# A change to a kernel

A Trainium2 kernel in raw Bass for eight cores. Each change is traced through the code before it is run; then its result is given, and at the end why.

## The inputs

The reference program's inputs, by name, type and shape, before any split over the cores:

~~~text
x: float32 [32, 256, 256]
ctx_1024: float32 [32, 256, 256]
itok_BxS2_4_31999: int32 [32, 256]
ctxb_2048x64: float32 [32, 256, 64]
L0_xattn_A: float32 [64, 64]
L0_xattn_Bmat: float32 [256, 64]
L0_xattn_Cmat: float32 [64, 256]
L0_xattn_W_in: float32 [256, 256]
L0_xattn_b_in: float32 [256]
L0_xattn_W_qkv: float32 [768, 256]
L0_xattn_b_qkv: float32 [768]
L0_xattn_W_o: float32 [256, 256]
L0_xattn_b_o: float32 [256]
L0_xattn_W_prog: float32 [256, 64]
L0_xattn_b_prog: float32 [256]
L0_xattn_g1: float32 [256]
L0_xattn_beta1: float32 [256]
L0_xattn_g2: float32 [256]
L0_xattn_beta2: float32 [256]
~~~

## The kernel

This version passes the check below. Parts that the changes do not touch are left out, as marked.

~~~python
from contextlib import ExitStack
import concourse.bass as bass
from concourse import mybir
F32 = mybir.dt.float32
F32R = mybir.dt.float32r
ALU = mybir.AluOpType
ACT = mybir.ActivationFunctionType
AX = mybir.AxisListType
P = 128
EPS = 1e-5
CORES = 8
def xattn_seq_kernel(nc, x, ctx_in, probs, A, Bmat, Cmat, W_in, b_in, W_qkv, b_qkv, W_o, b_o,
                     W_prog, b_prog, g1, beta1, g2, beta2, out):
    B, T, H = x.shape
    S = A.shape[0]
    PR = probs.shape[2]
    HD = 32
    NH = H // HD
    NG = H // P
    NJ = P // HD
    NC = T // P
    MR = 3 * HD
    SCALE = float(HD) ** -0.5
    TQ = P // B
    TO = P // B
    NK = T // TO
    HV = HD + 1
    NS = 3
    STACK = 16 * 3
    VECS, WEIGHTS, ROWS = 8, 6, 4
    assert TO == 32 and 2 * S == P
    stack = ExitStack()
    with stack:
        def sb(name, shape, dt=F32):
            return stack.enter_context(nc.sbuf_tensor(name, shape, dt))
        def sem(name):
            return stack.enter_context(nc.semaphore(name))
        def sems(name, n):
            return [sem(f"{name}{i}") for i in range(n)]
# ... lines 40 to 44 left out
        wkv_lo = sb("wkv_lo", [P, NG, 2 * H], F32R)
        woT = sb("woT", [P, NG, H])
        wu = sb("wu", [P, NG, S])
        aT2 = sb("aT2", [P, S])
        c2 = sb("c2", [P, H])
        vecs = sb("vecs", [P, 5, NG])
        bqk_perm = sb("bqk_perm", [P, 4])
# ... lines 52 to 60 left out
        prob_part = sb("prob_part", [P, PR])
        prob_meanT = sb("prob_meanT", [PR, B, TO])
        x_in = sb("x_in", [P, B, NC, H])
        c_in = sb("c_in", [P, B, NC, H])
# ... lines 65 to 76 left out
        neg_max = sb("neg_max", [P, NG, NC, MR + NH])
        first_probs = sb("first_probs", [P, 2 * NG, NJ, TO])
        probs_exp = [sb(f"probs_exp{i}", [P, 2 * NG, NJ, T]) for i in range(B)]
        resid = sb("resid", [P, NK, H])
        rinv = sb("rinv", [P, NH])
        o_sb = sb("o_sb", [P, NH, HD])
        oT_first = sb("oT_first", [P, NG, P])
        oT_pair = [sb(f"oT_pair{i}", [P, NG, 2, B, TO]) for i in range(2)]
        stat2 = sb("stat2", [P, 6])
        mv2 = sb("mv2", [P, 2])
# ... lines 87 to 89 left out
        xn2T = sb("xn2T", [P, NG, P])
        out_sb = sb("out_sb", [P, 2, H])
        yu = sb("yu", [P, NK, B, TO])
        def in_probs(i, rows, first, width):
            return probs_exp[i][0:rows].rearrange("p n j t -> p (n j t)")[:, first:first + width]
        wqkv_nat = in_probs(B - 1, P, 0, 6 * H).rearrange("p (r h) -> p r h", h=H)
        wT = in_probs(B - 1, P, 6 * H, NG * 3 * H).rearrange("p (k c) -> p k c", k=NG)
        prob_in = in_probs(B - 1, P, 12 * H, T // TQ * PR)
        wo_nat = in_probs(B - 2, P, 0, NG * H).rearrange("p (r h) -> p r h", h=H)
        win_nat = in_probs(B - 2, P, NG * H, NG * H).rearrange("p (r h) -> p r h", h=H)
        bmat = in_probs(B - 2, P, 2 * NG * H, NG * S).rearrange("p (r s) -> p r s", s=S)
        a_twice = in_probs(B - 2, S, 5 * H, P)
        wprog_nat = in_probs(B - 2, P, 6 * H, NG * PR).rearrange("p (r s) -> p r s", s=PR)
        wprogT = in_probs(B - 2, PR, 7 * H, H)
        wu_raw = in_probs(B - 2, P, 8 * H, NG * S).rearrange("p (k s) -> p k s", k=NG)
        unit = [stack.enter_context(nc.psum_tensor(f"unit{i}", [P, NJ, T], F32)) for i in range(NS)]
        bank = [stack.enter_context(nc.psum_tensor(f"bank{i}", [P, 2, T], F32)) for i in range(2)]
        flat0 = bank[0][:].rearrange("p a b -> p (a b)")
        values_v = flat0[:, 0:NH * HV].rearrange("p (h d) -> p h d", d=HV)
        pair_v = [values_v, unit[0][:, 2:4].rearrange("p a b -> p (a b)")[:, 0:NH * HV]
                  .rearrange("p (h d) -> p h d", d=HV)]
        u_bank = bank[1][S:P, 1, 0:P]
        turn_bank = bank[1][:, 0, :].rearrange("p (g t) -> p g t", g=NG)
        y_bank = [bank[1][:, 1, :]] + [unit[2][:, 2, :]] * (NK - 1)
        z_bank = unit[0][0:S, 0, 0:B]
        out_bank = [unit[1][:, 2 * i, :] for i in range(2)]
        first_maxT = flat0[:, NH * HV:NH * HV + P]
        first_bank = bank[1][:].rearrange("p a (m t) -> p (a m) t", t=TO)
        clock_bank = unit[2][0:S, 0:2].rearrange("p a b -> p (a b)")
        weights_in = sem("weights_in")
        wqkv_in = sem("wqkv_in")
        norm_in = sem("norm_in")
        vecs_in = sem("vecs_in")
        rows_in = sem("rows_in")
        resid_in = sem("resid_in")
        wkv_ready = sem("wkv_ready")
        wq_ready = sem("wq_ready")
        indicators = sem("indicators")
        bias_psum = sem("bias_psum")
        bias_ready = sem("bias_ready")
        consts_pool = sem("consts_pool")
        consts_dve = sem("consts_dve")
        weights_turned = sem("weights_turned")
        weights_taken = sem("weights_taken")
# ... lines 134 to 175 left out
        o_done = sem("o_done")
        oT_psum = sem("oT_psum")
        oT_done = sem("oT_done")
        y_psum = sem("y_psum")
        x1_done = sem("x1_done")
        dve_stat2 = sem("dve_stat2")
        dve_mv2 = sem("dve_mv2")
        stats2_done = sem("stats2_done")
        pool_pow2 = sem("pool_pow2")
        norm2_done = sem("norm2_done")
        base_done = sem("base_done")
        x2T_psum = sem("x2T_psum")
        x2T_done = sem("x2T_done")
        u_psum = sem("u_psum")
        u_done = sem("u_done")
        out_psum = sem("out_psum")
        out_done = sem("out_done")
        stored = sems("stored", 2)
        z_ready = sem("z_ready")
        y_ready = sem("y_ready")
        def wait(eng, s, value):
            if value > 0:
                eng.wait_ge(s, value)
        uses = []
        for s in range(B):
            uses += [("maxima", s - 1, 1)] if 0 < s < B - 1 else []
            uses += [("scores", s, 0), ("scores", s, 1)]
            uses += [("logits", s - 1, 2), ("logits", s - 1, 3)] if s else []
            uses += [("maxima", s, 0)] if s < B - 1 else []
            uses += [("scores", s, 2), ("scores", s, 3)]
            uses += [("logits", s, 0), ("logits", s, 1)]
        uses += [("logits", B - 1, 2), ("logits", B - 1, 3)]
        def unit_of(what, b, n):
            if what == "maxima" and b == B - 1:
                what, n = "scores", 2 + n
            elif (what, b, n) == ("maxima", B - 2, 1):
                return bank[1]
            return unit[uses.index((what, b, n)) % NS]
        def score_block(b, n):
            return divmod(n, 2) if b < B - 1 else (n % 2, n // 2)
        def x_bank(b):
            return bank[b % 2][:] if b else unit[1][:, 0:2]
        def maxima_spread(b, g):
            return (q_stack[b % NS][MR:MR + NH, :, g],
                    unit_of("maxima", b, g)[MR:MR + NH, 0:1, :].broadcast_to([NH, NJ, T]))
        def first_spread(b, g):
            return (q_stack[b % NS][MR:MR + NH, :, g, 0:TO],
                    first_maxT[MR:MR + NH, 0:TO].unsqueeze(1).broadcast_to([NH, NJ, TO]))
        last_parts = [(slice(0, H // 2), out_bank[(NK - 1) % 2][:, 0:H // 2]), (slice(H // 2, H), turn_bank[:, 0])]
        block = stack.enter_context(nc.Block())
        @block.sync
        def _(sp):
            sp.dma_start(wqkv_nat, W_qkv.rearrange("(r p) h -> p r h", p=P)).then_inc(wqkv_in, 16)
            for n, v in enumerate((g1, beta1)):
                sp.dma_start(vecs[:, n, :], v.rearrange("(g p) -> p g", p=P), allow_slow_non_contiguous=True)\
                    .then_inc(norm_in, 16)
            def load_xc(b):
                sp.dma_start(x_in[:, b], x[b].rearrange("(c p) h -> p c h", p=P)).then_inc(xc_in[b], 16)
                sp.dma_start(c_in[:, b], ctx_in[b].rearrange("(c p) h -> p c h", p=P)).then_inc(xc_in[b], 16)
            def load_small(loads, done):
                for dst, src in loads:
                    sp.dma_start(dst, src, allow_slow_non_contiguous=True).then_inc(done, 16)
            load_xc(1)
            bqk_by_head = b_qkv[0:2 * H].rearrange("(g j d) -> j d g", j=NJ, d=HD)
            vec_loads = [(vecs[:, 2 + n, :], v.rearrange("(g p) -> p g", p=P)) for n, v in enumerate((g2, beta2, b_in))]
            vec_loads += [(bqk_perm[j:P:NJ, :], bqk_by_head[j]) for j in range(NJ)]
            vec_loads += [(bv_nat[:], b_qkv[2 * H:3 * H].rearrange("(g p) -> p g", p=P))]
# ... lines 243 to 256 left out
            row_loads = [
                (bo_row[:], b_o.rearrange("(a h) -> a h", a=1).broadcast_to([P, H])),
                (bprog_row[:], b_prog.rearrange("(a h) -> a h", a=1).broadcast_to([P, H])),
                (c2[0:S, :], Cmat), (c2[S:P, :], Cmat),
            ]
            assert len(row_loads) == ROWS
            def stack_part(b, dst, src, rows, done):
                for r in rows:
                    sp.dma_start(dst[b % NS][HD * r:HD * r + HD].bitcast(F32).rearrange("p j g t -> p j (g t)"),
                                 src[b % 2][:].bitcast(F32).rearrange("p g t -> p (g t)")).then_inc(done[b], 16)
            for b in range(B):
                wait(sp, logit_psum, 4 * (b - NS + 1))
                sp.wait_ge(k_high, b + 1)
                stack_part(b, k_stack, k_hi, (0, 1), k_stacked)
# ... lines 271 to 278 left out
                if b == 1:
                    for i in range(B):
                        sp.dma_start(resid[TO * i:TO * i + TO], x[i].rearrange("(k t) h -> t k h", t=TO))\
                            .then_inc(resid_in, 16)
            for k in range(NK):
                sp.wait_ge(out_done, k + 1 + (k == NK - 1))
                sp.dma_start(out[:, TO * k:TO * k + TO], out_sb[:, k % 2]).then_inc(stored[k % 2], 16)
            for n in range(2):
                sp.wait_ge(stored[n], 16 * (NK // 2))
        @block.gpsimd
        def _(pool):
            pool.memset(ident[:], 0.0).then_inc(consts_pool, 1)
            pool.memset(sel_batch[:], 1.0 / T).then_inc(consts_pool, 1)
            pool.wait_ge(consts_pool, 2)
            pool.affine_select(out=ident[:], in_=ident[:], compare_op=ALU.not_equal, fill=1.0, base=0,
                               pattern=[[-1, P]], channel_multiplier=1).then_inc(consts_pool, 1)
            pool.affine_select(out=sel_batch[:], in_=sel_batch[:], compare_op=ALU.is_ge, fill=0.0, base=0,
                               pattern=[[-TQ, B]], channel_multiplier=1).then_inc(consts_pool, 1)
            pool.wait_ge(consts_pool, 4)
            pool.affine_select(out=sel_batch[:], in_=sel_batch[:], compare_op=ALU.is_ge, fill=0.0, base=TQ - 1,
                               pattern=[[TQ, B]], channel_multiplier=-1).then_inc(consts_pool, 1)
            pool.memset(neg_max[:], 0.0).then_inc(consts_pool, 1)
            pool.wait_ge(consts_pool, 6)
            pool.wait_ge(consts_dve, 1)
            def deviations(b, first=0, last=4):
                pool.wait_ge(stats1_done[b], 1 + (first == 0 and last == 2))
                pool.tensor_tensor(rstd1[:, b, first:last], rstd1[:, b, first:last], minus_half[:, first:last], ALU.pow)\
                    .then_inc(pool_pow1[b], 1)
            def normalise(b, with_c):
                pool.wait_ge(pool_pow1[b], 1 + (b == 0))
                for n, (src, done) in enumerate(((x_in, x_normed), (c_in, c_normed))[0:1 + with_c]):
                    for c in range(NC):
                        m = 2 * n + c
                        last = pool.tensor_scalar(src[:, b, c], src[:, b, c],
                                                  nmean1[:, b, m:m + 1], rstd1[:, b, m:m + 1], ALU.add, ALU.mult)
                    last.then_inc(done[b], 1)
            deviations(0, 2, 4)
            deviations(0, 0, 2)
            normalise(0, False)
            deviations(1)
            normalise(1, False)
            deviations(2)
            normalise(2, True)
            deviations(3)
            normalise(3, True)
            pool.wait_ge(sums_done, 3)
            pool.wait_ge(resid_in, 16 * B)
            pool.tensor_tensor(resid[:], resid[:], bo[:].unsqueeze(1).broadcast_to([P, NK, H]), ALU.add)\
                .then_inc(resid_pre, 1)
            for k in range(NK):
                pool.wait_ge(stats2_done, k + 1)
                pool.tensor_tensor(rstd2[:], rstd2[:], minus_half[:, 0:1], ALU.pow).then_inc(pool_pow2, 1)
                pool.wait_ge(norm2_done, k + 1)
                pool.tensor_tensor(resid[:, k], resid[:, k], mod[:], ALU.add).then_inc(base_done, 1)
        @block.scalar
        def _(act):
# ... lines 335 to 339 left out
            def indicator(n):
                act.activation(k_stack[n][MR:MR + NH], ident[MR:MR + NH, MR:MR + NH]
                               .rearrange("p (g j) -> p j g", j=NJ).unsqueeze(3).broadcast_to([NH, NJ, NG, T]),
                               ACT.Identity).then_inc(indicators, 1)
# ... lines 344 to 357 left out
            def rows_transposed(b):
                act.wait_ge(cT_psum, b + 1)
                wait(act, v_psum, b)
                act.activation(cnT_hi[:], bank[1 - b % 2][:], ACT.Identity).then_inc(cT_done, 1)
                act.wait_ge(xT_psum, b + 1)
                wait(act, q_psum, b)
                act.activation(xnT[:], x_bank(b), ACT.Identity).then_inc(xT_done, 1)
            def keys(b):
                act.wait_ge(k_psum, b + 1)
                act.wait_ge(bias_ready, 1)
                if b >= 2:
                    act.wait_ge(k_stacked[b - 2], STACK)
                for g in range(NG):
                    last = act.activation(k_hi[b % 2][:, g], bank[b % 2][:, g], ACT.Identity, bias=bqk[:, 2 + g:3 + g])
                last.then_inc(k_high, 1)
            def queries(b):
                act.wait_ge(q_psum, b + 1)
                act.wait_ge(bias_ready, 2)
                if b >= 2:
                    act.wait_ge(q_stacked[b - 2], STACK)
                for g in range(NG):
                    last = act.activation(q_hi[b % 2][:, g], bank[1 - b % 2][:, g], ACT.Identity, bias=bqk[:, g:g + 1])
                last.then_inc(q_high, 1)
            def keep_values(b):
                act.wait_ge(v_psum, b + 1)
                act.wait_ge(consts_dve, 3)
                for c in range(NC):
                    last = act.activation(v_aug[:, b, c, :, 0:HD],
                                          bank[b % 2][:, c].rearrange("p (h d) -> p h d", d=HD), ACT.Identity)
                last.then_inc(v_done, 1)
            def spread_maxima(b, g):
                act.wait_ge(maxT_psum, 2 * b + g + 1)
                act.activation(*maxima_spread(b, g), ACT.Identity).then_inc(maxT_done[g], 1)
            def exponentials(b, n):
                if b >= B - 2:
                    act.wait_ge(sums_done, 3)
                act.wait_ge(logit_psum, 4 * b + n + 1)
                act.activation(probs_exp[b][:, n], unit_of("logits", b, n)[:], ACT.Exp, scale=SCALE).then_inc(exp_done, 1)
            def setup_copies(n):
                act.wait_ge(weights_turned, 4 + n)
                if n == 0:
                    for r in range(NG):
                        last = act.activation(woT[:, :, P * r:P * r + P],
                                              unit[0][:, r].rearrange("p (k c) -> p k c", k=NG), ACT.Identity)
                else:
                    for k in range(NG):
                        act.activation(bv[:, k:k + 1], unit[1][:, 1, P + k:P + k + 1], ACT.Identity, bias=bv_nat[:, k:k + 1])
                    act.activation(wprogT, unit[1][0:PR, 0, :], ACT.Identity)
                    act.activation(aT2[:], unit[1][:, 1, 0:S], ACT.Identity)
                    act.activation(prob_meanT[:], unit[1][0:PR, 3, 0:B].unsqueeze(2).broadcast_to([PR, B, TO]), ACT.Identity)
                    nat = unit[1][:, 2, 0:NG * S].rearrange("p (k s) -> p k s", k=NG)
                    for k in range(NG):
                        act.activation(wu[:, k], nat[:, k], ACT.Identity, scale=vecs[:, 2, k:k + 1])
# ... lines 411 to 418 left out
            for s in range(-1, B):
# ... lines 420 to 441 left out
                if s + 2 < B:
                    rows_transposed(s + 2)
                if s == -1:
                    setup_copies(1)
                if s == B - 1:
                    act.wait_ge(first_logits, 2 * NG)
                    act.activation(first_probs[:], first_bank.rearrange("p (n j) t -> p n j t", j=NJ), ACT.Exp, scale=SCALE)\
                        .then_inc(first_exp, 1)
                    spread_maxima(s, 0)
                    act.wait_ge(oT_psum, 1)
                    act.activation(oT_first[:], turn_bank, ACT.Identity).then_inc(oT_done, 1)
                if s >= 0:
                    exponentials(s, 0)
                    exponentials(s, 1)
            exponentials(B - 1, 2)
            exponentials(B - 1, 3)
            for t in range(1, T):
                act.wait_ge(z_ready, t)
                act.activation(yu[0:S, t // TO, :, t % TO], z_bank, ACT.Silu).then_inc(y_ready, 1)
        @block.vector
        def _(dve):
            dve.memset(minus_half[:], -0.5).then_inc(consts_dve, 1)
            dve.memset(table_seed[:], 0.0).then_inc(consts_dve, 1)
            dve.memset(v_aug[:, :, :, :, HD:HV], 1.0).then_inc(consts_dve, 1)
            dve.memset(yu[0:S, 0, :, 0:1], 0.0).then_inc(y_ready, 1)
            def statistics(b, first=0, last=4):
                for m in range(first, last):
                    ins = dve.bn_stats(stat1[:, b, m], (x_in, c_in)[m // NC][:, b, m % NC])
                ins.then_inc(dve_stat1[b], 1)
                dve.wait_ge(dve_stat1[b], 1 + (first == 0 and last == 2))
                for m in range(first, last):
                    ins = dve.bn_aggr(mv1[:, b, m], stat1[:, b, m])
                ins.then_inc(dve_mv1[b], 1)
                dve.wait_ge(dve_mv1[b], 1 + (first == 0 and last == 2))
                dve.tensor_scalar(nmean1[:, b, first:last], mv1[:, b, first:last, 0], -1.0, None, ALU.mult)
                dve.tensor_scalar(rstd1[:, b, first:last], mv1[:, b, first:last, 1], EPS, None, ALU.add)\
                    .then_inc(stats1_done[b], 1)
            def normalise_c(b):
                dve.wait_ge(pool_pow1[b], 1)
                for c in range(NC):
                    m = 2 + c
                    last = dve.tensor_scalar(c_in[:, b, c], c_in[:, b, c],
                                             nmean1[:, b, m:m + 1], rstd1[:, b, m:m + 1], ALU.add, ALU.mult)
                last.then_inc(c_normed[b], 1)
            def context_low(b):
                dve.wait_ge(cT_done, b + 1)
                dve.tensor_tensor(cnT_lo[:], bank[1 - b % 2][:], cnT_hi[:].bitcast(F32), ALU.subtract).then_inc(c_split, 1)
            def keys_low(b):
                if b >= 2:
                    dve.wait_ge(k_stacked[b - 2], STACK)
                dve.wait_ge(k_high, b + 1)
                for g in range(NG):
                    last = dve.scalar_tensor_tensor(k_lo[b % 2][:, g], bank[b % 2][:, g], bqk[:, 2 + g:3 + g],
                                                    k_hi[b % 2][:, g].bitcast(F32), ALU.add, ALU.subtract)
                last.then_inc(k_split, 1)
            def queries_low(b):
                if b >= 2:
                    dve.wait_ge(q_stacked[b - 2], STACK)
                dve.wait_ge(q_high, b + 1)
                for g in range(NG):
                    last = dve.scalar_tensor_tensor(q_lo[b % 2][:, g], bank[1 - b % 2][:, g], bqk[:, g:g + 1],
                                                    q_hi[b % 2][:, g].bitcast(F32), ALU.add, ALU.subtract)
                last.then_inc(q_split, 1)
            dve.wait_ge(c0_in, 16)
# ... lines 506 to 519 left out
            dve.wait_ge(bias_psum, 1)
            dve.tensor_tensor(bqk[:, 2:4], unit[0][:, 0, 2:4], bqk_perm[:, 2:4], ALU.add).then_inc(bias_ready, 1)
            context_low(0)
            dve.wait_ge(xc_in[1], 32)
            statistics(1)
            dve.wait_ge(bias_psum, 2)
            dve.tensor_tensor(bqk[:, 0:2], unit[0][:, 0, 0:2], bqk_perm[:, 0:2], ALU.add).then_inc(bias_ready, 1)
            keys_low(0)
            queries_low(0)
            normalise_c(1)
            dve.wait_ge(weights_in, 16 * WEIGHTS)
            dve.tensor_reduce(prob_part[:], prob_in.rearrange("p (t s) -> p s t", s=PR), AX.X, ALU.add)\
                .then_inc(consts_dve, 1)
            dve.wait_ge(xc_in[2], 32)
# ... lines 534 to 538 left out
            def divide_first():
                dve.wait_ge(o_psum, 1)
                dve.reciprocal(rinv[:], values_v[:, :, HD]).then_inc(dve_rinv, 1)
                dve.wait_ge(dve_rinv, 1)
                dve.tensor_tensor(o_sb[:], values_v[:, :, 0:HD], rinv[:].unsqueeze(2).broadcast_to([P, NH, HD]),
                                  ALU.mult).then_inc(o_done, 1)
            def divide_pair(w, half):
                n = 2 * w + half + 1
                dve.wait_ge(pair_psum, n)
                dve.reciprocal(rinv[:], pair_v[half][:, :, HD]).then_inc(pair_rinv, 1)
                dve.wait_ge(pair_rinv, n)
                dve.tensor_tensor(o_sb[:], pair_v[half][:, :, 0:HD], rinv[:].unsqueeze(2).broadcast_to([P, NH, HD]),
                                  ALU.mult).then_inc(pair_o_done, 1)
            def keep_pair(w, half):
                dve.wait_ge(pairT_psum, 2 * w + half + 1)
                for g in range(NG):
                    dve.tensor_copy(oT_pair[w % 2][:, g, :, 2 * half:2 * half + 2],
                                    turn_bank[:, g].rearrange("p (b i t) -> p i b t", b=2, i=2)).then_inc(pairT_done, 1)
            def spread_maxima(b, g):
                dve.wait_ge(maxT_psum, 2 * b + g + 1)
                dve.tensor_copy(*maxima_spread(b, g)).then_inc(maxT_done[g], 1)
            def setup_sums():
                dve.wait_ge(rows_in, 16 * ROWS)
                dve.wait_ge(weights_turned, 6)
                rest = unit_of("maxima", 0, 0)
                dve.tensor_tensor(bo[:], rest[:, 2], bo_row[:], ALU.add).then_inc(sums_done, 1)
                dve.tensor_tensor(mod[:], rest[:, 3], bprog_row[:], ALU.add).then_inc(sums_done, 1)
                dve.wait_ge(maxT_done[0], 1)
                dve.tensor_copy(bu[S:P, :], rest[S:P, 1, 0:1]).then_inc(sums_done, 1)
            def maximum(b, n):
                g, c = score_block(b, n)
                dve.wait_ge(score_psum, 4 * b + n + 1)
                dve.wait_ge(consts_pool, 6)
                wait(dve, maxT_psum, 2 * (b - 1) + g + 1)
                dve.tensor_reduce(neg_max[:, g, c, MR + NJ * g:MR + NJ * g + NJ], unit_of("scores", b, n)[:],
                                  AX.X, ALU.max, negate=True).then_inc(max_done, 1)
            for s in range(B):
                if 1 <= s < B - 1:
# ... lines 577 to 597 left out
            def make_rows(k):
                dve.wait_ge(y_psum, k + 1)
                dve.wait_ge(resid_pre, 1)
                dve.tensor_tensor(resid[:, k], y_bank[k], resid[:, k], ALU.add).then_inc(x1_done, 1)
                dve.wait_ge(x1_done, k + 1)
                dve.bn_stats(stat2[:], resid[:, k]).then_inc(dve_stat2, 1)
                dve.wait_ge(dve_stat2, k + 1)
                dve.bn_aggr(mv2[:], stat2[:]).then_inc(dve_mv2, 1)
                dve.wait_ge(dve_mv2, k + 1)
                dve.tensor_scalar(nmean2[:], mv2[:, 0:1], -1.0, None, ALU.mult)
                dve.tensor_scalar(rstd2[:], mv2[:, 1:2], EPS, None, ALU.add).then_inc(stats2_done, 1)
                dve.wait_ge(pool_pow2, k + 1)
                dve.tensor_scalar(xn2[:], resid[:, k], nmean2[:], rstd2[:], ALU.add, ALU.mult).then_inc(norm2_done, 1)
            def make_input(k):
                dve.wait_ge(x2T_psum, k + 1)
                dve.tensor_copy(xn2T[:], turn_bank).then_inc(x2T_done, 1)
                dve.wait_ge(u_psum, k + 1)
                dve.tensor_scalar(yu[S:P, k].rearrange("p b t -> p (b t)"), u_bank, bu[S:P, :], None, ALU.add)\
                    .then_inc(u_done, 1)
            def output(k):
                dve.wait_ge(out_psum, k + 1)
                dve.wait_ge(base_done, k + 1)
                wait(dve, stored[k % 2], 16 * (k // 2))
                dve.tensor_tensor(out_sb[:, k % 2], out_bank[k % 2], resid[:, k], ALU.add).then_inc(out_done, 1)
            make_rows(0)
            make_input(0)
            for half in range(2):
                divide_pair(0, half)
                keep_pair(0, half)
            make_rows(1)
            make_input(1)
            divide_pair(1, 0)
            keep_pair(1, 0)
            for k in range(2, NK):
                make_rows(k)
                if k < NK - 1:
                    divide_pair((k + 1) // 2, 1 - k % 2)
                make_input(k)
                if k < NK - 1:
                    keep_pair((k + 1) // 2, 1 - k % 2)
                output(k - 2)
            output(NK - 2)
            k = NK - 1
            dve.wait_ge(base_done, NK)
            dve.wait_ge(stored[k % 2], 16 * (k // 2))
            for n, (cols, src) in enumerate(last_parts):
                dve.wait_ge(out_psum, NK + n)
                dve.tensor_tensor(out_sb[:, k % 2, cols], src, resid[:, k, cols], ALU.add).then_inc(out_done, 1)
        @block.tensor
        def _(pe):
            def transposes(src, b, dst):
                for c in range(NC):
                    for k in range(NG):
                        last = pe.transpose(dst[:, k, P * c:P * c + P], src[:, b, c, P * k:P * k + P], ident[:])
                return last
            def raise_clock(n):
                for _ in range(n):
                    pe.matmul(bank[0][:, 0, 0:P], ident[:], ident[:], start=True, stop=True)
            pe.wait_ge(consts_pool, 3)
            raise_clock(8)
            pe.wait_ge(wqkv_in, 16)
            for r in range(6):
                dst = unit[r // 2][:].rearrange("p a b -> p (a b)")
                for k in range(NG):
                    c = 256 * (r % 2) + P * k
# ... lines 663 to 665 left out
            def shift_bias(dst, blocks):
                for n, r in enumerate(blocks):
                    for k in range(NG):
                        last = pe.matmul(dst[:, n:n + 1], wT[:, k, P * r:P * r + P], vecs[:, 1, k:k + 1],
                                         start=(k == 0), stop=(k == NG - 1))
                return last
            def setup_rest(n):
                if n == 0:
                    pe.wait_ge(weights_in, 16 * WEIGHTS)
                    pe.wait_ge(bias_ready, 2)
                    for r in range(NG):
                        for k in range(NG):
                            last = pe.transpose(unit[0][:, r, P * k:P * k + P], wo_nat[:, r, P * k:P * k + P], ident[:])
                elif n == 1:
                    pe.wait_ge(vecs_in, 16 * VECS)
                    for r in range(NG):
                        pe.transpose(unit[1][0:PR, 0, P * r:P * r + P], wprog_nat[:, r], ident[:])
                    pe.transpose(unit[1][:, 1, 0:S], a_twice, ident[0:S, 0:S])
                    last = shift_bias(unit[1][:, 1, P:P + 2], (4, 5))
                elif n == 2:
                    for k in range(NG):
                        for m in range(NG):
                            pe.matmul(unit[1][:, 2, S * k:S * k + S], win_nat[:, m, P * k:P * k + P], bmat[:, m],
                                      start=(m == 0), stop=(m == NG - 1))
                    pe.wait_ge(consts_dve, 4)
                    pe.wait_ge(consts_pool, 5)
                    last = pe.matmul(unit[1][0:PR, 3, 0:B], prob_part[:], sel_batch[:], start=True, stop=True)
                else:
                    rest = unit_of("maxima", 0, 0)
                    wait_unit("maxima", 0, 0)
                    for k in range(NG):
                        pe.matmul(rest[S:P, 1, 0:1], wu_raw[:, k], vecs[:, 3, k:k + 1], start=(k == 0), stop=False)
                    for m in range(NG):
                        pe.matmul(rest[S:P, 1, 0:1], bmat[:, m], vecs[:, 4, m:m + 1],
# ... lines 700 to 707 left out
            def context_transposed(b):
                pe.wait_ge(c_normed[b], 1)
                wait(pe, v_done, b)
                transposes(c_in, b, bank[1 - b % 2]).then_inc(cT_psum, 1)
            def x_transposed(b):
                pe.wait_ge(x_normed[b], 1)
                wait(pe, q_split, b)
                transposes(x_in, b, x_bank(b)).then_inc(xT_psum, 1)
            def product3(bnk, left, right, b):
                for n, (a, w) in enumerate(((0, 0), (0, 1), (1, 0))):
                    if a:
                        pe.wait_ge(c_split, b + 1)
                    elif b == 0:
                        pe.wait_ge(wkv_ready, NG * (w + 1))
                    for m in range(2):
                        for k in range(NG):
                            last = pe.matmul(bnk[:, m], left(a, w, k, m), right(a, w, k),
                                             start=(n == 0 and m == 0 and k == 0),
                                             stop=(n == 2 and m == 1 and k == NG - 1))
                return last
            def keys(b):
                if b:
                    pe.wait_ge(xT_done, b + 1)
                pe.wait_ge(cT_done, b + 1)
                product3(bank[b % 2], lambda a, w, k, g: (wkv_hi, wkv_lo)[w][:, k, P * g:P * g + P],
                         lambda a, w, k: (cnT_hi, cnT_lo)[a][:, k], b).then_inc(k_psum, 1)
            def queries(b):
                pe.wait_ge(xT_done, b + 1)
                pe.wait_ge(c_split, b + 1)
                for g in range(NG):
                    for k in range(NG):
                        last = pe.matmul(bank[1 - b % 2][:, g], wq[:, k, P * g:P * g + P], xnT[:, k],
                                         start=(k == 0), stop=(k == NG - 1))
                last.then_inc(q_psum, 1)
            def project_values(b):
                pe.wait_ge(k_split, b + 1)
                product3(bank[b % 2], lambda a, w, k, c: (cnT_hi, cnT_lo)[a][:, k, P * c:P * c + P],
                         lambda a, w, k: (wkv_hi, wkv_lo)[w][:, k, H:2 * H], b).then_inc(v_psum, 1)
            def wait_unit(what, b, n):
                at = uses.index((what, b, n))
                if at >= NS:
                    what, b, n = uses[at - NS]
                    if what == "scores":
                        pe.wait_ge(max_done, 4 * b + n + 1)
                    elif what == "logits":
                        pe.wait_ge(exp_done, 4 * b + n + 1)
                    else:
                        pe.wait_ge(maxT_done[n], b + 1)
                else:
                    pe.wait_ge(weights_taken, (7, 8, 6)[at])
            def scores(b, n):
                g, c = score_block(b, n)
                if n == 0:
                    pe.wait_ge(q_stacked[b], STACK)
                    pe.wait_ge(k_stacked[b], STACK)
                wait_unit("scores", b, n)
                for j in range(NJ):
                    last = pe.matmul(unit_of("scores", b, n)[:, j], q_stack[b % NS][0:MR, j, g, P * c:P * c + P],
                                     k_stack[b % NS][0:MR, j, g], start=True, stop=True)
                last.then_inc(score_psum, 1)
            def maxima(b, g):
                if ("maxima", b, g) in uses:
                    wait_unit("maxima", b, g)
                pe.wait_ge(max_done, 4 * b + 2 * g + 2 if b < B - 1 else 4 * b + g + 3)
                for c in range(NC):
                    last = pe.transpose(unit_of("maxima", b, g)[0:MR + NH, 0, P * c:P * c + P], neg_max[:, g, c], ident[:])
                last.then_inc(maxT_psum, 1)
            def logits(b, n):
                g, c = divmod(n, 2)
                wait_unit("logits", b, n)
                pe.wait_ge(sums_done, 3)
                pe.wait_ge(indicators, min(b + 1, NS))
                pe.wait_ge(maxT_done[g], b + 1)
                for j in range(NJ):
                    last = pe.matmul(unit_of("logits", b, n)[:, j], k_stack[b % NS][0:MR + NH, j, g, P * c:P * c + P],
                                     q_stack[b % NS][0:MR + NH, j, g], start=True, stop=True)
                last.then_inc(logit_psum, 1)
            def first_maxima(b, g):
                pe.wait_ge(max_done, 4 * b + g + 1)
                pe.transpose(first_maxT[0:MR + NH], neg_max[:, g, 0], ident[:]).then_inc(first_maxT_psum, 1)
            def first_tile_logits(b, n):
                g, c = divmod(n, 2)
                pe.wait_ge(first_maxT_done[g], 1)
                for j in range(NJ):
                    last = pe.matmul(first_bank[:, NJ * n + j], k_stack[b % NS][0:MR + NH, j, g, P * c:P * c + P],
                                     q_stack[b % NS][0:MR + NH, j, g, 0:TO], start=True, stop=True)
                last.then_inc(first_logits, 1)
# ... lines 795 to 797 left out
            context_transposed(0)
            shift_bias(unit[0][:, 0, 2:4], (2, 3)).then_inc(bias_psum, 1)
            x_transposed(0)
            for s in range(-1, B - 1):
                if s == -1:
                    keys(0)
                    shift_bias(unit[0][:, 0, 0:2], (0, 1)).then_inc(bias_psum, 1)
                    pe.wait_ge(wq_ready, 1)
                    queries(0)
# ... lines 807 to 836 left out
            def values_first(b):
                for h in range(NH):
                    g, j = divmod(h, NJ)
                    for c in range(NC):
                        if b == B - 1:
                            weights = first_probs[:, 2 * g + c, j]
                        else:
                            weights = probs_exp[b][:, 2 * g + c, j, 0:TO]
                        last = pe.matmul(values_v[TO * b:TO * b + TO, h], weights, v_aug[:, b, c, h],
                                         start=(c == 0), stop=(c == NC - 1), tile_position=(0, TO * b))
                return last
            def window_start(w):
                return min(TO + 2 * TO * w, T - 2 * TO)
            def values_pair(w, half, first, last):
                if first == 0 and w:
                    pe.wait_ge(pair_o_done, 2 * (w - 1) + half + 1)
                at = window_start(w)
                for n in range(first, last):
                    side, h, c = n // (NH * NC), n // NC % NH, n % NC
                    g, j = divmod(h, NJ)
                    b = 2 * half + side
                    prod = pe.matmul(pair_v[half][2 * TO * side:2 * TO * side + 2 * TO, h],
                                     probs_exp[b][:, 2 * g + c, j, at:at + 2 * TO], v_aug[:, b, c, h],
                                     start=(c == 0), stop=(c == NC - 1), tile_position=(0, 2 * TO * side))
                    if n == 2 * NH * NC - 1:
                        prod.then_inc(pair_psum, 1)
            def out_transposed():
                pe.wait_ge(o_done, 1)
                for g in range(NG):
                    last = pe.transpose(turn_bank[:, g], o_sb[:].rearrange("p h d -> p (h d)")[:, P * g:P * g + P],
                                        ident[:])
                last.then_inc(oT_psum, 1)
            def pair_transposed(w, half):
                pe.wait_ge(pair_o_done, 2 * w + half + 1)
                pe.wait_ge(u_done, 1 if w == 0 else 2)
                for g in range(NG):
                    last = pe.transpose(turn_bank[:, g], o_sb[:].rearrange("p h d -> p (h d)")[:, P * g:P * g + P],
                                        ident[:])
                last.then_inc(pairT_psum, 1)
            def out_project(k, part):
                cols, g = slice(H // 2 * (part // 2), H // 2 * (part // 2) + H // 2), part % 2
                if k == 0:
                    if part == 0:
                        pe.wait_ge(oT_done, 1)
                    left = oT_first[:, g]
                else:
                    w = (k - 1) // 2
                    first = TO * k - window_start(w)
                    if part == 0:
                        pe.wait_ge(pairT_done, NG * (2 * w + 2))
                    left = oT_pair[w % 2][:, g, first // TO].rearrange("p b t -> p (b t)")
                prod = pe.matmul(y_bank[k][:, cols], left, woT[:, g, cols], start=(g == 0), stop=(g == NG - 1))
                if part == 3:
                    prod.then_inc(y_psum, 1)
            def norm_transposed(k):
                pe.wait_ge(norm2_done, k + 1)
                for g in range(NG):
                    last = pe.transpose(turn_bank[:, g], xn2[:, P * g:P * g + P], ident[:])
                last.then_inc(x2T_psum, 1)
            def scan_input(k, g):
                if g == 0:
                    pe.wait_ge(x2T_done, k + 1)
                prod = pe.matmul(u_bank, wu[:, g], xn2T[:, g], start=(g == 0), stop=(g == NG - 1))
                if g == NG - 1:
                    prod.then_inc(u_psum, 1)
            def output(k, part):
                if part == 0:
                    wait(pe, out_done, k - 1)
                cols = slice(H // 2 * part, H // 2 * part + H // 2)
                prod = pe.matmul(out_bank[k % 2][:, cols], yu[:, k].rearrange("p b t -> p (b t)"), c2[:, cols],
                                 start=True, stop=True)
                if part == 1:
                    prod.then_inc(out_psum, 1)
            def keep_clock(columns, dst):
                pe.matmul(dst[:, 0:columns], wkv_hi[:, 0, 0:HD], wkv_hi[:, 0, 0:columns], start=True, stop=True)
            def keep_clock_tiled(columns):
                pe.matmul(clock_bank[:, 0:columns], aT2[:], woT[:, 0, 0:columns], start=True, stop=True)
            def turned(src, part):
                g, side = divmod(part, 2)
                at = P * g + S * side
                return pe.matmul(turn_bank[S * side:S * side + S, g], src[:, at:at + S], ident[:],
                                 start=True, stop=True, tile_position=(0, S * side))
            def pair_turned(k, part):
                if part == 0:
                    pe.wait_ge(pair_o_done, k + 2)
                    pe.wait_ge(u_done, k + 1)
                prod = turned(o_sb[:].rearrange("p h d -> p (h d)"), part)
                if part == 3:
                    prod.then_inc(pairT_psum, 1)
            def norm_turned(k, part):
                if part == 0:
                    pe.wait_ge(norm2_done, k + 1)
                prod = turned(xn2[:], part)
                if part == 3:
                    prod.then_inc(x2T_psum, 1)
            def out_project_tiled(k, part):
                side, n, g = part // 4, part // 2 % 2, part % 2
                w = (k - 1) // 2
                if part == 0:
                    pe.wait_ge(pairT_done, NG * (2 * w + 2))
                cols = slice(H // 2 * n, H // 2 * n + H // 2)
                left = oT_pair[w % 2][:, g, (TO * k - window_start(w)) // TO, 2 * side:2 * side + 2]
                prod = pe.matmul(y_bank[k][S * side:S * side + S, cols], left.rearrange("p b t -> p (b t)"), woT[:, g, cols],
                                 start=(g == 0), stop=(g == NG - 1), tile_position=(0, S * side))
                if part == 7:
                    prod.then_inc(y_psum, 1)
            def output_tiled(k, part):
                if part == 0:
                    wait(pe, out_done, k - 1)
                side, n = divmod(part, 2)
                cols = slice(H // 2 * n, H // 2 * n + H // 2)
                prod = pe.matmul(out_bank[k % 2][S * side:S * side + S, cols],
                                 yu[:, k, 2 * side:2 * side + 2].rearrange("p b t -> p (b t)"), c2[:, cols],
                                 start=True, stop=True, tile_position=(0, S * side))
                if part == 3:
                    prod.then_inc(out_psum, 1)
            e = B - 1
            free_bank = bank[1][0:HD].rearrange("p a b -> p (a b)")
            scores(e, 0)
            pe.wait_ge(q_split, B)
            pe.wait_ge(v_done, B)
            maxima(e - 1, 1)
            pe.wait_ge(exp_done, 4 * (e - 1))
            values_first(0)
            scores(e, 1)
            for b in range(1, e - 1):
                values_first(b)
            keep_clock(512, free_bank)
            logits(e - 1, 2)
            first_maxima(e, 0)
# ... lines 967 to 982 left out
            values_first(e).then_inc(o_psum, 1)
            maxima(e, 1)
            keep_clock(512, clock_bank[0:HD])
            keep_clock(256, clock_bank[0:HD])
            out_transposed()
            logits(e, 0)
            logits(e, 1)
            for part in range(4):
                out_project(0, part)
            logits(e, 2)
            logits(e, 3)
            values_pair(0, 0, 0, 16)
            norm_transposed(0)
            values_pair(0, 0, 16, 24)
            scan_input(0, 0)
            scan_input(0, 1)
            values_pair(0, 0, 24, 32)
            pe.wait_ge(exp_done, 4 * B)
            output_slots = {k: (17, 18, 26, 27) for k in range(3, NK)}
            output_slots.update({2: (2, 23, 26, 27), NK: (3, 4, 5, 6)})
            def four_values(w, half, n):
                values_pair(w, half, 4 * n, 4 * n + 4)
                keep_clock_tiled(64)
            def beside_step_first(at):
                if at in (1, 2, 4, 5, 6, 7, 8, 9):
                    four_values(0, 1, at - 1 - (at > 3))
                elif at == 3:
                    pair_transposed(0, 0)
                elif at == 12:
                    pair_transposed(0, 1)
                elif 14 <= at < 18:
                    out_project(1, at - 14)
                elif 18 <= at < 25 or at == 26:
                    four_values(1, 0, at - 18 - (at > 25))
                elif at == 25:
                    norm_transposed(1)
                elif at in (27, 28):
                    scan_input(1, at - 27)
                    keep_clock_tiled(64)
                else:
                    keep_clock_tiled(208)
            def beside_step(k, at):
                late = k == 2
                if k < NK and 1 + 2 * late <= at < 9 + 2 * late:
                    out_project_tiled(k, at - 1 - 2 * late)
                    keep_clock_tiled(64)
                elif late and at == 1:
                    pair_transposed(1, 0)
                elif k < NK - 1 and 9 + 2 * late <= at < 17 + 2 * late:
                    four_values((k + 1) // 2, 1 - k % 2, at - 9 - 2 * late)
                elif k < NK and 19 <= at < 23:
                    norm_turned(k, at - 19)
                    keep_clock_tiled(64)
                elif k < NK and at in (24, 25):
                    scan_input(k, at - 24)
                    keep_clock_tiled(64)
                elif k < NK - 1 and at >= 28:
                    pair_turned(k, at - 28)
                    keep_clock_tiled(64)
                elif at in output_slots[k]:
                    output_tiled(k - 2, output_slots[k].index(at))
                    keep_clock_tiled(64)
                else:
                    keep_clock_tiled(208)
            for t in range(1, T):
                k, at = t // TO + 1, t % TO
                pe.wait_ge(y_ready, t)
                if (t - 1) % TO == 0:
                    pe.wait_ge(u_done, (t - 1) // TO + 1)
                pe.matmul(z_bank, aT2[:], yu[:, (t - 1) // TO, :, (t - 1) % TO], start=True, stop=True).then_inc(z_ready, 1)
                if k == 1:
                    beside_step_first(at)
                else:
                    beside_step(k, at)
            pe.wait_ge(out_done, NK - 2)
            pe.wait_ge(y_ready, T)
            for cols, dst in last_parts:
                pe.matmul(dst, yu[:, NK - 1].rearrange("p b t -> p (b t)"), c2[:, cols], start=True, stop=True)\
                    .then_inc(out_psum, 1)
_BATCHED = {"x", "ctx_1024", "ctxb_2048x64"}
_INS = ["x", "ctx_1024", "ctxb_2048x64", "L0_xattn_A", "L0_xattn_Bmat", "L0_xattn_Cmat",
        "L0_xattn_W_in", "L0_xattn_b_in", "L0_xattn_W_qkv", "L0_xattn_b_qkv", "L0_xattn_W_o", "L0_xattn_b_o",
        "L0_xattn_W_prog", "L0_xattn_b_prog", "L0_xattn_g1", "L0_xattn_beta1", "L0_xattn_g2", "L0_xattn_beta2"]
def kernel(**inputs):
    import numpy as np
    import concourse.bacc as bacc
    from concourse import mybir as mb
    from concourse.bass_utils import run_bass_kernel_spmd
    nc = bacc.Bacc("TRN2", target_bir_lowering=False, num_devices=CORES)
    share = inputs["x"].shape[0] // CORES
    maps, args = [{} for _ in range(CORES)], []
    for name in _INS:
        a = np.ascontiguousarray(inputs[name])
        for core in range(CORES):
            maps[core][f"in_{name}"] = np.ascontiguousarray(a[core * share:(core + 1) * share]) if name in _BATCHED else a
        one = maps[0][f"in_{name}"]
        args.append(nc.dram_tensor(f"in_{name}", one.shape, mb.dt.from_np(one.dtype), kind="ExternalInput").ap())
    out = nc.dram_tensor("out_0", (share,) + inputs["x"].shape[1:], mb.dt.float32, kind="ExternalOutput").ap()
# ... lines 1081 to 1084 left out
~~~

## The check

Each version is built for the chip and then run in the instruction-level simulator with its race detector on. The run must end, and the outputs must be finite and agree with the reference within bounds. A version can fail by a data race, a semaphore race, a deadlock, NaN or inf, wrong values, a read of memory that it has not written, or a refusal by the build. The simulator fills memory that was never written with NaN and refuses most reads of bytes that still belong to an earlier tile.

## Change 1, to the kernel above

~~~diff
--- before.py
+++ after.py
@@ -111,8 +111,8 @@
         u_bank = bank[1][S:P, 1, 0:P]
         turn_bank = bank[1][:, 0, :].rearrange("p (g t) -> p g t", g=NG)
         y_bank = [bank[1][:, 1, :]] + [unit[2][:, 2, :]] * (NK - 1)
-        z_bank = unit[0][0:S, 0, 0:B]
-        out_bank = [unit[1][:, 2 * i, :] for i in range(2)]
+        z_tile = [unit[i][0:S, 0, 0:P].rearrange("p (b t) -> p b t", t=TO) for i in range(2)]
+        out_bank = unit[1][:, 2, :]
         first_maxT = flat0[:, NH * HV:NH * HV + P]
         first_bank = bank[1][:].rearrange("p a (m t) -> p (a m) t", t=TO)
         clock_bank = unit[2][0:S, 0:2].rearrange("p a b -> p (a b)")
@@ -191,6 +191,7 @@
         out_psum = sem("out_psum")
         out_done = sem("out_done")
         stored = sems("stored", 2)
+        z_input = sem("z_input")
         z_ready = sem("z_ready")
         y_ready = sem("y_ready")
         def wait(eng, s, value):
@@ -221,7 +222,7 @@
         def first_spread(b, g):
             return (q_stack[b % NS][MR:MR + NH, :, g, 0:TO],
                     first_maxT[MR:MR + NH, 0:TO].unsqueeze(1).broadcast_to([NH, NJ, TO]))
-        last_parts = [(slice(0, H // 2), out_bank[(NK - 1) % 2][:, 0:H // 2]), (slice(H // 2, H), turn_bank[:, 0])]
+        last_parts = [(slice(0, H // 2), out_bank[:, 0:H // 2]), (slice(H // 2, H), turn_bank[:, 0])]
         block = stack.enter_context(nc.Block())
         @block.sync
         def _(sp):
@@ -457,7 +458,7 @@
             exponentials(B - 1, 3)
             for t in range(1, T):
                 act.wait_ge(z_ready, t)
-                act.activation(yu[0:S, t // TO, :, t % TO], z_bank, ACT.Silu).then_inc(y_ready, 1)
+                act.activation(yu[0:S, t // TO, :, t % TO], z_tile[(t - 1) // TO % 2][:, :, (t - 1) % TO], ACT.Silu).then_inc(y_ready, 1)
         @block.vector
         def _(dve):
             dve.memset(minus_half[:], -0.5).then_inc(consts_dve, 1)
@@ -618,7 +619,7 @@
                 dve.wait_ge(out_psum, k + 1)
                 dve.wait_ge(base_done, k + 1)
                 wait(dve, stored[k % 2], 16 * (k // 2))
-                dve.tensor_tensor(out_sb[:, k % 2], out_bank[k % 2], resid[:, k], ALU.add).then_inc(out_done, 1)
+                dve.tensor_tensor(out_sb[:, k % 2], out_bank, resid[:, k], ALU.add).then_inc(out_done, 1)
             make_rows(0)
             make_input(0)
             for half in range(2):
@@ -903,14 +904,18 @@
                 if part == 0:
                     wait(pe, out_done, k - 1)
                 cols = slice(H // 2 * part, H // 2 * part + H // 2)
-                prod = pe.matmul(out_bank[k % 2][:, cols], yu[:, k].rearrange("p b t -> p (b t)"), c2[:, cols],
+                prod = pe.matmul(out_bank[:, cols], yu[:, k].rearrange("p b t -> p (b t)"), c2[:, cols],
                                  start=True, stop=True)
                 if part == 1:
                     prod.then_inc(out_psum, 1)
             def keep_clock(columns, dst):
                 pe.matmul(dst[:, 0:columns], wkv_hi[:, 0, 0:HD], wkv_hi[:, 0, 0:columns], start=True, stop=True)
             def keep_clock_tiled(columns):
-                pe.matmul(clock_bank[:, 0:columns], aT2[:], woT[:, 0, 0:columns], start=True, stop=True)
+                pe.matmul(clock_bank[:, 0:columns], aT2[0:S], woT[0:S, 0, 0:columns], start=True, stop=True)
+            def input_products(k):
+                pe.wait_ge(u_done, k + 1)
+                pe.matmul(z_tile[k % 2].rearrange("p b t -> p (b t)"), aT2[S:P], yu[S:P, k].rearrange("p b t -> p (b t)"),
+                          start=True, stop=False, tile_position=(S, 0), skip_group_check=True).then_inc(z_input, 1)
             def turned(src, part):
                 g, side = divmod(part, 2)
                 at = P * g + S * side
@@ -942,10 +947,10 @@
                     prod.then_inc(y_psum, 1)
             def output_tiled(k, part):
                 if part == 0:
-                    wait(pe, out_done, k - 1)
+                    wait(pe, out_done, k)
                 side, n = divmod(part, 2)
                 cols = slice(H // 2 * n, H // 2 * n + H // 2)
-                prod = pe.matmul(out_bank[k % 2][S * side:S * side + S, cols],
+                prod = pe.matmul(out_bank[S * side:S * side + S, cols],
                                  yu[:, k, 2 * side:2 * side + 2].rearrange("p b t -> p (b t)"), c2[:, cols],
                                  start=True, stop=True, tile_position=(0, S * side))
                 if part == 3:
@@ -998,6 +1003,7 @@
             scan_input(0, 1)
             values_pair(0, 0, 24, 32)
             pe.wait_ge(exp_done, 4 * B)
+            input_products(0)
             output_slots = {k: (17, 18, 26, 27) for k in range(3, NK)}
             output_slots.update({2: (2, 23, 26, 27), NK: (3, 4, 5, 6)})
             def four_values(w, half, n):
@@ -1019,6 +1025,9 @@
                 elif at in (27, 28):
                     scan_input(1, at - 27)
                     keep_clock_tiled(64)
+                elif at == 30:
+                    input_products(1)
+                    keep_clock_tiled(64)
                 else:
                     keep_clock_tiled(208)
             def beside_step(k, at):
@@ -1038,7 +1047,12 @@
                     keep_clock_tiled(64)
                 elif k < NK - 1 and at >= 28:
                     pair_turned(k, at - 28)
-                    keep_clock_tiled(64)
+                    if at == 30:
+                        input_products(k)
+                    else:
+                        keep_clock_tiled(64)
+                elif k == NK - 1 and at == 30:
+                    input_products(k)
                 elif at in output_slots[k]:
                     output_tiled(k - 2, output_slots[k].index(at))
                     keep_clock_tiled(64)
@@ -1048,13 +1062,14 @@
                 k, at = t // TO + 1, t % TO
                 pe.wait_ge(y_ready, t)
                 if (t - 1) % TO == 0:
-                    pe.wait_ge(u_done, (t - 1) // TO + 1)
-                pe.matmul(z_bank, aT2[:], yu[:, (t - 1) // TO, :, (t - 1) % TO], start=True, stop=True).then_inc(z_ready, 1)
+                    pe.wait_ge(z_input, (t - 1) // TO + 1)
+                pe.matmul(z_tile[(t - 1) // TO % 2][:, :, (t - 1) % TO], aT2[0:S], yu[0:S, (t - 1) // TO, :, (t - 1) % TO],
+                          start=False, stop=True, skip_group_check=True).then_inc(z_ready, 1)
                 if k == 1:
                     beside_step_first(at)
                 else:
                     beside_step(k, at)
-            pe.wait_ge(out_done, NK - 2)
+            pe.wait_ge(out_done, NK - 1)
             pe.wait_ge(y_ready, T)
             for cols, dst in last_parts:
                 pe.matmul(dst, yu[:, NK - 1].rearrange("p b t -> p (b t)"), c2[:, cols], start=True, stop=True)\
~~~

### Trace

**Step 1, the hunks.**
- `z_tile` replaces `z_bank`: two [S, B, TO] views at `unit[0][0:S, 0, 0:P]` and `unit[1][0:S, 0, 0:P]`. `out_bank` becomes the single `unit[1][:, 2, :]`.
- New semaphore `z_input`.
- `last_parts` uses the single `out_bank`.
- ACT reads column `(t - 1) % TO` of `z_tile[(t - 1) // TO % 2]`.
- DVE `output` reads the single `out_bank`.
- PE `output` writes the single `out_bank`; `keep_clock_tiled` contracts over rows 0:S only.
- New `input_products(k)`: a row-tile matmul that opens a z tile and increments `z_input`.
- `output_tiled` waits `out_done >= k` in place of `k - 1`.
- `input_products` is called before the loop, at step 30 of k = 1, and at step 30 of k = 2..6 and 7.
- The step matmul contracts over 0:S with `start=False`; its `u_done` wait becomes a `z_input` wait.
- The wait before the last products becomes `out_done >= NK - 1`.

**Step 2, sizes and banks.** `assert TO == 32 and 2 * S == P` gives B = 4, S = 64. The shapes agree with T = H = 256, so NG = NC = 2, NJ = 4, NK = 8. A unit is 4 x 256 x 4 = 4096 bytes, two PSUM banks: indices 0:2 in the first (A), 2:4 in the second (B). `z_tile[0]` is in unit0 A, `z_tile[1]` in unit1 A, `out_bank` in unit1 B. `pair_v[1]` is unit0 B, `clock_bank` unit2 A, the later `y_bank` unit2 B. During the scan nothing else is in unit0 A or unit1 A. A z tile is 128 fp32 columns, within one bank.

**Step 3, is the split sum the same arithmetic?** The old step multiplied all 128 rows of `aT2` by `yu[:, (t - 1) // TO, :, (t - 1) % TO]`. The new one splits the contraction into rows S:P (for all 32 times at once) and rows 0:S. The 128 columns come from `"p b t -> p (b t)"`, column 32b + t, and `z_tile` is divided with `t=TO`, also 32b + t. At t = 1 the column is 0 of tile 0; at t = 33 it is 0 of tile 1; at t = 255 it is 30 of tile 7, in `z_tile[1]`. ACT uses the same indices. The two sums cover each row once.

**Step 4, do the written bits allow adding?** `input_products` has `start=True`. By the Trainium skill's PSUM page, that clears the bits of the whole bank on the quadrants written (partitions 0-63) and sets them on the columns written, here all 128. A step with `start=False` therefore adds. Could another `start=True` clear them between? Within the scan, the beside work writes unit0 B, bank0, bank1, unit2 and unit1 B; none is unit0 A or unit1 A. The next opener of that bank is `input_products(k + 2)`. `stop=True` on a step does not change the bits. Each column receives exactly one step, since t advances by one.

**Step 5, is every tile opened?** k = 0 before the loop. k = 1 at t = 30 through `elif at == 30`. For k = 2..6, at = 30 reaches `k < NK - 1 and at >= 28`: earlier branches end at 25. For k = 7 that branch is false and `k == NK - 1 and at == 30` takes it. k = 8 opens nothing, and none is needed. At t = 32k + 1 the step waits `z_input >= k + 1`; exactly k + 1 increments exist by then, all from PE. The wait needs all of them.

**Step 6, reuse of a z tile.** `input_products(k)` issues at t = 32(k - 1) + 30, after `wait_ge(y_ready, t)`. The previous use of its bank is tile k - 2, last read by ACT at t = 32(k - 1). The `y_ready` count includes DVE's memset, so value t means the activation at t - 1 has ended; for k = 2, `y_ready >= 62` covers the activation at 32. Meanwhile the steps and ACT use the other bank. Within one tile, step t + 1 waits `y_ready >= t + 1`, so ACT's read at t has ended before PE writes that bank again.

**Step 7, row tiles.** The skill forbids two row tiles writing one bank at once. `input_products` sits in row tile 64, steps in row tile 0. For tile 0 the first step waits on `z_input` from the finished product. For later tiles the concurrent steps write the other bank, and the first step on the new bank waits too. `keep_clock_tiled` is in row tile 0 but writes unit2 A. The operands `aT2[S:P]` and `yu[S:P, k]` both start at partition 64, matching `tile_position=(S, 0)`, and the output starts at 0, matching its column. `aT2` is written over its full 128 partitions in `setup_copies`; `yu[S:P, k]` is written whole by `make_input`, before `u_done`.

**Step 8, first overwrite of unit0 and unit1.** With B = 4 `uses` has 37 entries; the last users are logits (3,3) in unit0, (3,1) in unit1, (3,2) in unit2. `pe.wait_ge(exp_done, 4 * B)` stands before `input_products(0)`, so all exponentials have read them. `maxima(e, 0)` lay in unit1 and was consumed before `logits(e, 1)` by `maxT_done[g]`.

**Step 9, single out_bank and its waits.** Does PE overwrite what DVE still reads? `output_tiled(k)` waits for k increments, so outputs 0..k - 1 have been read. Can that hang? `output_tiled(0)` skips the wait. `output_tiled(1)`, k = 3 at 17, needs DVE's `output(0)`. That follows `keep_pair(1, 1)`, fed by `pair_turned(2, ...)` at 28..31 of k = 2, and `out_psum` 1 from slot 27. Middle: `output_tiled(4)` at k = 6 needs `output(3)`, run in DVE's k = 5 with products from slot 27 of k = 5. Last: `output_tiled(6)` at t = 227 needs `output(5)`, after `make_input(7)`, whose inputs come at slots 19..25 of k = 7, and `out_psum` 6 from slot 27. Then `out_done >= 7` is met by `output(6)`. All waits point to issued work.

**Step 10, the added u_done waits.** At t = 30, `u_done >= 2` needs `scan_input(1, 1)`, issued at 28. For k = 2..6, `pair_turned` part 0 already asked the same at 28. For k = 7, `u_done >= 8` needs the scan products at 24 and 25; DVE's earlier `output(4)` had its products at k = 6. For k = 0 the scan products precede the loop. No cycle. The moved wait comes earlier than the old one, so later `turn_bank` writes remain after DVE's `u_bank` reads.

**Step 11, final products.** The first part writes unit1 B after `out_done >= 7`. The second writes `turn_bank`, whose `x2T_done` 8 was waited for in `scan_input(7, 0)`. `y_ready >= T` covers `yu[0:S, 7]`. Pending-group checks are addressed explicitly by `skip_group_check=True` on both the opener and the steps.

**Step 12, weighing.** No fault is found. The riskiest new access is the partial accumulation into a z tile opened by another row tile. It is closed by `pe.wait_ge(z_input, (t - 1) // TO + 1)` with the alternating banks. The left-out parts of `setup_copies` and `kernel` do not bear on this. The forecast is that the version passes; what remains is the builder's treatment of strided accumulation.

Verdict before the run: it passes the check (chance of passing: 84 in 100).

### Result

The version passed the check.

## Why change 1 passed

A near version failed with a data race:

~~~text
PsumBankConflict: PSUM bank conflict (core 0): PE WRITE(unit0) and the earlier PE WRITE(unit0) both use PSUM bank 0, partitions 0-31, and nothing orders them: the earlier instruction is PE instruction #474 and engine PE is only synchronized with PE instructions through #465. PSUM collision: two Tensor Engine matmuls from different row tiles (stationary operands at SBUF partitions 64 and 0, tiling mode 64x64) write the same PSUM bank quadrant (partitions 0-63 and 0-63) without ordering. The PE array runs different row tiles of one tiling mode concurrently; on trn2 this is NRT error 1004 (PSUM_COLLISION) at 4 or more fp32 columns per matmul and silently wrong sums at 1-2 columns.
[cut]
~~~

From that version to this one:

~~~diff
--- before.py
+++ after.py
@@ -192,4 +192,5 @@
         out_done = sem("out_done")
         stored = sems("stored", 2)
+        z_input = sem("z_input")
         z_ready = sem("z_ready")
         y_ready = sem("y_ready")
@@ -915,5 +916,5 @@
                 pe.wait_ge(u_done, k + 1)
                 pe.matmul(z_tile[k % 2].rearrange("p b t -> p (b t)"), aT2[S:P], yu[S:P, k].rearrange("p b t -> p (b t)"),
-                          start=True, stop=False, tile_position=(S, 0), skip_group_check=True)
+                          start=True, stop=False, tile_position=(S, 0), skip_group_check=True).then_inc(z_input, 1)
             def turned(src, part):
                 g, side = divmod(part, 2)
@@ -1062,5 +1063,5 @@
                 pe.wait_ge(y_ready, t)
                 if (t - 1) % TO == 0:
-                    pe.wait_ge(u_done, (t - 1) // TO + 1)
+                    pe.wait_ge(z_input, (t - 1) // TO + 1)
                 pe.matmul(z_tile[(t - 1) // TO % 2][:, :, (t - 1) % TO], aT2[0:S], yu[0:S, (t - 1) // TO, :, (t - 1) % TO],
                           start=False, stop=True, skip_group_check=True).then_inc(z_ready, 1)
~~~

The easiest place to break is the first step on the first z tile. `input_products` starts the sum from `aT2[S:P]` (row tile 64). The step adds from `aT2[0:S]` (row tile 0), into the same bank and partitions 0-63. The deciding rule is in the message and the PSUM skill page: different row tiles of one tiling mode must not write one bank quadrant without ordering, and queue order alone does not provide that.

`.then_inc(z_input, 1)` on the opener and `pe.wait_ge(z_input, (t - 1) // TO + 1)` before the step make the product's completion a condition of the first add. From then on, `y_ready` holds each step back until ACT has read the last, and `z_tile[k % 2]` puts the next opener in the other bank.

The near version lacked only the semaphore, its increment and that wait; its `u_done` wait shows that the opener's input is ready, not that the opener has ended. Its message names two PE writes to `unit0` with operands at partitions 64 and 0, the earlier being PE #474, while PE is synchronised only through #465. The numbers fit `input_products(0)` (eight `values_pair` products separate it from `scan_input(0, 1)`, the last product behind `u_done` 1) and the step at t = 1, whose `y_ready` wait is met by DVE's memset alone. On a chip (not run) the message gives error 1004 or wrong sums.

The trace in hindsight. The forecast was right. Step 7 decided it: it named the two row tiles, the shared bank and the `z_input` wait, which is exactly what the near version lacks. Step 4 is false in "Each column receives exactly one step": `range(1, T)` gives 255 steps for 256 tile times, so time 31 of tile 7 (columns 31, 63, 95 and 127) gets none; ACT never reads it, so nothing changes. The other counts hold on recount: 37 uses, `z_input` k + 1, t = 62 and 227, `out_done` 7. The pass settles, in the simulator, the doubt about the builder accepting strided accumulation with `skip_group_check=True`; the chip was not run.

To carry over. When one PSUM sum is split between two TensorE row tiles of one tiling mode, check that a wait that shows the first tile's matmul complete (such as on a semaphore incremented by it), or an explicit drain, stands before the second tile's first matmul, and not only a wait that shows its inputs ready.
